# A change to a kernel

A Trainium2 kernel in raw Bass. Each change is traced through the code before it is run; then its result is given, and at the end why.

## The inputs

From the reference program:

~~~python
kernel_name = 'mk_gnn_preln_d4_gnn_r16_a962d7'
~~~

The reference program's inputs, by name, type and shape:

~~~text
x: float32 [6250, 128]
src: int32 [100000]
dst: int32 [100000]
edge_attr_3: float32 [100000, 3]
L0_gnn_W1: float32 [128, 128]
L0_gnn_b1: float32 [128]
L0_gnn_W2: float32 [128, 128]
L0_gnn_b2: float32 [128]
L2_gnn_W: float32 [128, 128]
L2_gnn_b: float32 [128]
L3_gnn_W1: float32 [131, 128]
L3_gnn_b1: float32 [128]
L3_gnn_W2: float32 [128, 128]
L3_gnn_b2: float32 [128]
L3_gnn_gamma: float32 [128]
L3_gnn_beta: float32 [128]
~~~

## The kernel

This version passes the check below. Parts that the changes do not touch are left out, as marked.

~~~python
import math
import concourse.bass as bass
from concourse import mybir
from contextlib import ExitStack
P = 128
N_NODES = 6250
N_EDGES = 100000
D_EDGE = 3
TILES = 4
CHUNK = TILES * P
CHUNKS = math.ceil(N_EDGES / CHUNK)
DST_ROW = CHUNK // 2
DST_ROWS = CHUNKS * CHUNK // DST_ROW
BLOCKS = math.ceil(N_NODES / P)
GROUP = 4
NB = math.ceil(BLOCKS / GROUP) * GROUP
GROUPS = NB // GROUP
STEPS = CHUNKS + BLOCKS - 1
RING = 7
LAG = 3
PIECES = 4
PIECE = NB // PIECES
NORM_GROUPS = 6
UNROLL = 4
LONG = 12
HOTS = 4
CAPS = 8
CAP_DIM = P // CAPS
LN_EPS = 1e-5
FAR = 2 * RING
# ... lines 31 to 33 left out
CONV1, CONV2, CAPS1, CAPS2, CAPS3, MEAN, EDGE = range(7)
PASSES = range(7)
GATHERS = (CONV1, CONV2, CAPS1, MEAN, EDGE)
SLOTS = {CONV1: FAR, CONV2: FAR, CAPS1: RING, CAPS2: RING, CAPS3: RING, MEAN: FAR, EDGE: FAR}
def uses_before(p, j, kind):
    return sum(CHUNKS // SLOTS[g] for g in kind if g < p and j < SLOTS[g])
def build(nc, x_in, src_in, dst_in, dst_rows_in, row_last_in, last_row_in, last_col_in, attr_in, w1, b1, w2, b2, w_mean, b_mean,
          w_edge, b_edge, w_out, b_out, gamma, beta, out):
    fp32, bf16, i32 = mybir.dt.float32, mybir.dt.bfloat16, mybir.dt.int32
    ALU = mybir.AluOpType
    ACT = mybir.ActivationFunctionType
    AX = mybir.AxisListType.X
    ds = bass.ds
    ctx = ExitStack()
    with ctx:
        def sb(name, shape, dt=fp32):
            return ctx.enter_context(nc.sbuf_tensor(name, shape, dt))
        def psum(name, shape, dt=fp32):
            return ctx.enter_context(nc.psum_tensor(name, shape, dt))
        def sem(name):
            return ctx.enter_context(nc.semaphore(name))
        x = sb("x", [P, NB, P])
        h = sb("h", [P, NB, P])
        acc = sb("acc", [P, NB, P])
# ... lines 58 to 65 left out
        wide = sb("wide", [P, 2, GROUP, P])
# ... lines 67 to 75 left out
        ring = sb("ring", [P, RING, TILES * P])
        onehot = sb("onehot", [P, HOTS, TILES, P])
        hots = sb("hots", [P, HOTS, 2, TILES * P], bf16)
        zu = sb("zu", [P, 2, TILES * P])
        wide_o = zu[:, :, :].rearrange("p i (t f) -> p i t f", f=P)
        logit = sb("logit", [P, 2, TILES * CAPS])
        prob = sb("prob", [P, 2, TILES * CAPS])
        prob_n = sb("prob_n", [P, 2, TILES * CAPS])
        psums = sb("psums", [P, 2, TILES])
        msg = sb("msg", [P, 2, TILES * P])
        attr_c = sb("attr_c", [P, 2, TILES * D_EDGE])
        attr_t = sb("attr_t", [TILES * D_EDGE, 2, P])
        last_row = sb("last_row", [1, CHUNKS], i32)
        last_col = sb("last_col", [P, 2], i32)
        iota = sb("iota", [P, 256])
        iota_c = sb("iota_c", [P, 2])
        key_row = sb("key_row", [1, CHUNKS], i32)
# ... lines 93 to 97 left out
        before = sb("before", [P, 2, 256])
# ... lines 99 to 113 left out
        WM = sb("WM", [P, P])
        WE = sb("WE", [P, P])
        WE_attr = sb("WE_attr", [TILES * D_EDGE, TILES, P])
        WO = sb("WO", [P, P])
        B1 = sb("B1", [P, P])
        B2 = sb("B2", [P, P])
        BM = sb("BM", [P, P])
        BE = sb("BE", [P, P])
        BO = sb("BO", [P, P])
        GA = sb("GA", [P, P])
        BT = sb("BT", [P, P])
# ... lines 125 to 133 left out
        tables = {p: nc.dram_tensor(f"table{p}", [NB * P, P], fp32, kind="Internal").ap() for p in GATHERS}
        hot_rows = nc.dram_tensor("hot_rows", [STEPS, P, 2 * TILES * P], bf16, kind="Internal").ap()
        z_rows = nc.dram_tensor("z_rows", [CHUNKS, P, TILES * P], fp32, kind="Internal").ap()
# ... lines 137 to 160 left out
        landed = sem("landed")
        slot_free = sem("slot_free")
        hot_ready = sem("hot_ready")
        hot16_ready = sem("hot16_ready")
        hots_saved = [sem(f"hots_saved{k}") for k in range(HOTS)]
        hots_loaded = [sem(f"hots_loaded{k}") for k in range(HOTS)]
        share_ready = sem("share_ready")
        share_seen = sem("share_seen")
        turned = sem("turned")
        hot_t_ready = sem("hot_t_ready")
        u_ready = sem("u_ready")
        zu_ready = sem("zu_ready")
        logit_ready = sem("logit_ready")
        prob_ready = sem("prob_ready")
# ... lines 175 to 179 left out
        msg_ready = sem("msg_ready")
        step_summed = sem("step_summed")
# ... lines 182 to 207 left out
        ENGINE = mybir.EngineType
        BY_TABLE = "the staircase's chunks and steps lie in these ranges for every sorted dst"
        def chunks_of(engine, s0, n):
            return nc.values_load_multi_w_load_instructions(
                chunk_tab[0:1, ds(s0, n)], engines=[engine], min_val=0, max_val=CHUNKS - 1,
                skip_runtime_bounds_check_because=BY_TABLE)[1]
        def in_range(value):
            return value & 255
        def block_of(s, chunk):
            return ((s + 0) - chunk).with_bounds(min_val=0, max_val=BLOCKS - 1)
        def ring_at(chunk, p=CAPS1):
            return (chunk % SLOTS[p]) * (TILES * P)
        def ring_of(p):
            return far_flat if SLOTS[p] == FAR else ring_flat
        def slot(p, j):
            return ring_of(p)[:, j * TILES * P:(j + 1) * TILES * P]
        class Step:
            def __init__(self, s0, k, at):
                self.s0, self.k, self.at = s0, k, at
                self.fixed = isinstance(s0, int)
            def __add__(self, c):
                return self.at(self.k + c)
            def __sub__(self, c):
                return self.at(self.k - c)
            def in_rounds(self, each, c):
                c += self.k // UNROLL * each
                if self.fixed:
                    return self.s0 // UNROLL * each + c
                return self.at((each, c))
            def back(self, d):
                return Step(self.s0, self.k - d, self.at)
        def steps_from(eng, s0, n=UNROLL):
            values = {}
            def at(c):
                if isinstance(s0, int):
                    return s0 + c
                if c not in values:
                    if isinstance(c, tuple):
                        values[c] = eng.snap(s0 * (c[0] // UNROLL) + c[1])
                    else:
                        values[c] = eng.snap(s0 + c)
                return values[c]
            return [Step(s0, k, at) for k in range(n)]
        def over_steps(eng, engine, body, lag, unroll=UNROLL):
            def rounds(s0, first, n):
                chunks = chunks_of(engine, s0 if first else s0 - UNROLL, n if first else UNROLL + n)
                off = 0 if first else UNROLL
                for k, s in enumerate(steps_from(eng, s0, n)):
                    body(s, k, lambda d, k=k: chunks[off + k - d], lambda d, k=k: not first or k >= d)
            assert (STEPS - UNROLL) % unroll == 0
            rounds(0, True, UNROLL)
            with eng.Fori(0, (STEPS - UNROLL) // unroll) as g:
                rounds(g * unroll + UNROLL, False, unroll)
            if lag:
                chunks = chunks_of(engine, STEPS - UNROLL, UNROLL)
                for k, s in enumerate(steps_from(eng, STEPS, lag)):
                    body(s, k, lambda d, k=k: chunks[UNROLL + k - d], lambda d, k=k: d > k)
        assert GROUPS % 2 == 1 and UNROLL % HOTS == 0
        def message(eng, buf, chunk, shares):
            return eng.tensor_tensor(
                msg[:, buf, :].rearrange("p (c d) -> p c d", d=CAP_DIM),
                ring_flat[:, ds(ring_at(chunk), TILES * P)].rearrange("p (c d) -> p c d", d=CAP_DIM),
                prob_n[:, shares, :].unsqueeze(2).to_broadcast([P, TILES * CAPS, CAP_DIM]), ALU.mult)
        def hots_there(s, n):
            return s.in_rounds(16, 16 * (1 + (n - 1) * (STEPS // HOTS)))
        SUM_LAG = {CAPS1: 2, CAPS2: 3, CAPS3: 3}
        def piece(buf, q):
            return buf[:, q * PIECE:(q + 1) * PIECE]
        def group_block(buf, g, t):
            return buf[:, ds(g * GROUP, GROUP), :][:, t, :]
        row_last_i = wide_t[:, 0, :, :].rearrange("p t f -> p (t f)").bitcast(i32)[:, 0:DST_ROWS]
        row_last = wide_t[:, 1, :, :].rearrange("p t f -> p (t f)")[:, 0:DST_ROWS]
        less_rows = h[:, :, :].rearrange("p b f -> p (b f)").bitcast(bf16)
        less = onehot[:, :, :, :].rearrange("p k t f -> p (k t f)").bitcast(bf16)
        def near(b):
            half, at = divmod(b, NB // 2)
            place = acc[:, :, :].rearrange("p b f -> p (b f)") if half == 0 else \
                tmp.rearrange("p b f -> p (b f)")
            return place[:, at * DST_ROW:(at + 1) * DST_ROW].bitcast(i32)
        SPLIT_ORDER = sorted(((i, q) for i in range(3) for q in range(PIECES)),
                             key=lambda iq: (2 * iq[0] + iq[1], -iq[0]))
        PART_ORDER = [iq for iq in SPLIT_ORDER if iq[0] < 2]
        CUTS = [(g, min(g + 4, GROUPS)) for g in range(0, GROUPS, 4)]
        NORMED = [0, NORM_GROUPS, 2 * NORM_GROUPS, 3 * NORM_GROUPS, 3 * NORM_GROUPS + GROUPS]
        BIAS = [(B1, b1), (B2, b2), (BM, b_mean), (BE, b_edge), (BO, b_out), (GA, gamma), (BT, beta)]
        N_W = 16 * (5 + TILES + len(BIAS) + 1)
# ... lines 294 to 336 left out
                def publish(j, q, p=p, there_sems=there_sems, per_chunk=per_chunk, same_kind=same_kind):
                    sp.wait_ge(there_sems[j], (q + 1) * per_chunk + uses_before(p, j, same_kind) * per_chunk)
                    sp.sem_inc(landed, 1)
                def free(key, j, q, p=p):
                    if p == CAPS1:
                        sp.wait_ge(z_saved[j], (q + 1) * 16)
                        sp.sem_inc(z_seen, 1)
                    sp.wait_ge(step_summed, in_range(key) + (1 + STEPS * p))
                    sp.sem_inc(slot_free, 1)
                def keys_of(c0, n):
                    return nc.values_load_multi_w_load_instructions(
                        key_row[0:1, ds(c0, n)], engines=[ENGINE.SP], min_val=0,
                        max_val=STEPS - 1, skip_runtime_bounds_check_because=BY_TABLE)[1]
                def far_round(q, first):
                    c0 = q * FAR
                    for half in range(2):
                        frees = not first or half
                        if frees:
                            keys = keys_of(c0 + (half - 1) * RING, RING)
                        for j in range(RING):
                            publish(half * RING + j, q)
                            if frees:
                                free(keys[j], None, None)
# ... lines 360 to 398 left out
        def _(pool):
            nc.gpsimd.memset(WE_attr[:, :, :], 0.0).then_inc(consts_ready, 1)
            nc.gpsimd.iota(iota[:, :], pattern=[[1, 256]], base=0, channel_multiplier=0,
                           allow_small_or_imprecise_dtypes=True).then_inc(consts_ready, 1)
            nc.gpsimd.iota(node_id[:, :], pattern=[[P, NB]], base=0, channel_multiplier=1,
                           allow_small_or_imprecise_dtypes=True).then_inc(consts_ready, 1)
            nc.gpsimd.iota(iota_c[:, :], pattern=[[P, 2]], base=0, channel_multiplier=1,
                           allow_small_or_imprecise_dtypes=True).then_inc(consts_ready, 1)
            nc.gpsimd.memset(ones[:, :], 1.0).then_inc(consts_ready, 1)
            nc.gpsimd.memset(next_row[:, :], 0.0).then_inc(ident_ready, 1)
            nc.gpsimd.memset(next_block[:, :], 0.0).then_inc(ident_ready, 1)
            nc.gpsimd.memset(ident[:, :], 0.0).then_inc(ident_ready, 1)
            nc.gpsimd.memset(ident16[:, :], 0.0).then_inc(ident_ready, 1)
            pool.wait_ge(ident_ready, 4)
            for m, base in ((ident, 0), (ident16, 0), (next_row, -1), (next_block, P - 1)):
                nc.gpsimd.affine_select(out=m[:, :], in_=m[:, :], compare_op=ALU.not_equal, fill=1.0,
                                        base=base, pattern=[[-1, P]], channel_multiplier=1)\
                  .then_inc(ident_ready, 1)
            for q in range(PIECES):
                pool.wait_ge(rows_found, q + 1)
                for b in range(q * PIECE, (q + 1) * PIECE):
                    nc.gpsimd.indirect_dma_start(
                        out=near(b), out_offset=None, in_=dst_rows_in,
                        in_offset=bass.IndirectOffsetOnAxis(ap=found_i[:, b:b + 1], axis=0))\
                      .then_inc(near_in[q], 16)
            pool.wait_ge(src_loaded, 16)
            def stage(r, half, n):
                nc.gpsimd.tensor_copy(rows_idx[:, half, 0:n, :].rearrange("p j t -> p (j t)"),
                                      src[:, ds(r * (n * TILES), n * TILES)]).then_inc(idx_staged, 1)
            def messages(m):
                G = STEPS * (CAPS1 + m)
                def body(s, k, chunk, have):
                    pool.wait_ge(step_summed, s + (G - 1))
                    pool.wait_ge(share_ready, s + (G + 1))
                    pool.sem_inc(share_seen, 1)
                    message(nc.gpsimd, k % 2, chunk(0), k % 2).then_inc(msg_ready, 1)
                over_steps(pool, ENGINE.Pool, body, 0, LONG)
            for n, p in enumerate(GATHERS):
                before_this = CHUNKS * p
                slots, rounds = SLOTS[p], CHUNKS // SLOTS[p]
                staged_before = sum(CHUNKS // SLOTS[g] for g in GATHERS[:n])
                def round_of(r, half, first, last, p=p, before_this=before_this, slots=slots,
                             staged_before=staged_before):
                    pool.wait_ge(idx_staged, r + (1 + staged_before))
                    pool.sem_inc(idx_seen, 1)
                    for j in range(slots):
                        if not first:
                            pool.wait_ge(slot_free, r * slots + (before_this + j + 1 - slots))
                            pool.sem_inc(free_seen, 1)
                        if j == slots - 1 and not last:
# ... lines 449 to 455 left out
                if before_this:
                    pool.wait_ge(slot_free, before_this)
                stage(0, 0, slots)
                pool.wait_ge(table_stored, 16 * len(CUTS) * (n + 1))
                round_of(0, 0, True, False)
                round_of(1, 1, False, False)
# ... lines 462 to 466 left out
                if p == CAPS1:
                    for m in (1, 2):
                        messages(m)
            pool.wait_ge(slot_free, CHUNKS * EDGE + 1)
            nc.gpsimd.tensor_tensor(x[:, :, :], x[:, :, :], BT[:, :].unsqueeze(1).to_broadcast([P, NB, P]),
                                    ALU.add).then_inc(beta_added, 1)
        @block.tensor
        def _(pe):
# ... lines 475 to 483 left out
            nc.tensor.matmul(ps_b[:, 0:NB], lhsT=next_block[:, :], rhs=first_edge[:, 1:NB + 1],
                             start=False, stop=True).then_inc(next_first, 1)
            pe.wait_ge(w_loaded, N_W)
            def node_product(m, weights):
                base = GROUPS * m
                def turn(g, i):
                    pe.wait_ge(node_in, g + (base + 1))
                    for t in range(GROUP):
                        last = nc.tensor.transpose(node_tp[i][:, t * P:(t + 1) * P], wide[:, i, t, :],
                                                   ident[:, :])
                    last.then_inc(node_turned, 1)
                def multiply(g, i):
                    pe.wait_ge(node_t, g + (base + 1))
                    if not (isinstance(g, int) and g + base < 2):
                        pe.wait_ge(node_out, g + (base - 1))
                    for t in range(GROUP):
                        last = nc.tensor.matmul(node_prod[i][:, t * P:(t + 1) * P],
                                                lhsT=wide_t[:, i, t, :], rhs=weights[:, :],
                                                start=True, stop=True)
                    last.then_inc(node_mm, 1)
# ... lines 504 to 514 left out
            def sum_step(s, k, p, rows, sums=ps_sum):
                pe.wait_ge(hot_ready, s + (1 + STEPS * p))
                if not (s.fixed and s + STEPS * p < len(sums)):
                    pe.wait_ge(step_added, s + (STEPS * p + 1 - len(sums)))
                for t in range(TILES):
                    last = nc.tensor.matmul(sums[k % len(sums)][:, 0:P], lhsT=onehot[:, k % HOTS, t, :],
                                            rhs=rows(t), start=(t == 0), stop=(t == TILES - 1))
                last.then_inc(step_summed, 1)
            def plain_pass(p):
                def body(s, k, chunk, have):
                    pe.wait_ge(landed, in_range(chunk(0)) + (1 + CHUNKS * p))
                    rows = ring_of(p)[:, ds(ring_at(chunk(0), p), TILES * P)]
                    sum_step(s, k, p, lambda t: rows[:, t * P:(t + 1) * P], plain_sums)
                over_steps(pe, ENGINE.PE, body, 0)
            def caps_pass(n, p):
                G = STEPS * p
                lag = SUM_LAG[p]
                def body(s, k, chunk, have):
                    if have(0):
                        if p == CAPS1:
                            pe.wait_ge(hot16_ready, s + (G + 1))
                            for t in range(TILES):
                                last = nc.tensor.transpose(ps_t[k % 2][:, t * P:(t + 1) * P],
                                                           hots[:, k % HOTS, 0, t * P:(t + 1) * P],
                                                           ident16[:, :])
                            last.then_inc(turned, 1)
                            pe.wait_ge(hot_t_ready, s + (G + 1))
                        else:
                            pe.wait_ge(hots_loaded[k % HOTS], hots_there(s, n))
                        if p > CAPS1 or have(2):
                            pe.wait_ge(zu_ready, s + (G - 1))
                        parts = parts_flat[:, ds(block_of(s, chunk(0)) * (3 * P), 3 * P)]
                        for t in range(TILES):
                            for i in range(3):
                                last = nc.tensor.matmul(
                                    ps_u[k % 2][:, t * P:(t + 1) * P],
                                    lhsT=hots[:, k % HOTS, 1, t * P:(t + 1) * P],
                                    rhs=parts[:, i * P:(i + 1) * P], start=(i == 0), stop=(i == 2))
                        last.then_inc(u_ready, 1)
                    if have(lag):
                        pe.wait_ge(msg_ready, s + (G + 1 - lag))
                        sum_step(s.back(lag), k - lag, p,
                                 lambda t: msg[:, (k - lag) % 2, t * P:(t + 1) * P])
                over_steps(pe, ENGINE.PE, body, lag, UNROLL if p == CAPS1 else LONG)
            def edge_pass():
                G = STEPS * EDGE
                def body(s, k, chunk, have):
                    if have(0):
                        pe.wait_ge(attr_ready, s + (G + 1))
                        nc.tensor.transpose(ps_a[0:TILES * D_EDGE, 0:P], attr_c[:, k % 2, :],
                                            ident[:, :]).then_inc(attr_turned, 1)
                        pe.wait_ge(attr_t_ready, s + (G + 1))
                        if have(2):
                            pe.wait_ge(pre_ready, s + (G - 1))
                        nc.tensor.matmul(ps_u[k % 2][:, :], lhsT=attr_t[:, k % 2, :],
                                         rhs=WE_attr_flat, start=True, stop=True).then_inc(attr_mm, 1)
                    if have(2):
                        pe.wait_ge(msg_ready, s + (G - 1))
                        sum_step(s.back(2), k - 2, EDGE, lambda t: msg[:, k % 2, t * P:(t + 1) * P])
                over_steps(pe, ENGINE.PE, body, 2)
# ... lines 575 to 592 left out
        def _(act):
            roots = [0]
            def root(buf):
                roots[0] += 1
                act.wait_ge(root_in, roots[0])
                nc.scalar.activation(buf, buf, ACT.Sqrt).then_inc(root_out, 1)
            def node_product(m, ahead=None):
                base = GROUPS * m
                def one(g, i):
                    act.wait_ge(node_turned, g + (base + 1))
                    if not (isinstance(g, int) and g + base < 2):
                        act.wait_ge(node_mm, g + (base - 1))
                    nc.scalar.activation(wide_t[:, i, :, :].rearrange("p t f -> p (t f)"), node_tp[i][:, :],
                                         ACT.Copy).then_inc(node_t, 1)
                if ahead is None:
                    ahead = lambda g: None
# ... lines 609 to 621 left out
            def norm_rows(source, to, func=ACT.Relu, groups=NORM_GROUPS):
                root(small[:, 2, :])
                norms[0] += 1
                act.wait_ge(moments_ready, norms[0])
                if not groups:
                    return
                with act.Fori(0, groups) as g:
                    norm_group(source, to, func, g)
            def norm_group(source, to, func, g):
                for t in range(GROUP):
                    last = nc.scalar.activation(group_block(to, g, t), group_block(source, g, t), func,
                                                bias=group_block(shift_cols, g, t),
                                                scale=group_block(rstd_cols, g, t))
                last.then_inc(blocks_normed, 1)
# ... lines 636 to 638 left out
                def squares(q):
                    nc.scalar.activation(piece(tmp, q), piece(buf, q), ACT.Square).then_inc(squared, 1)
                def roots_of(q):
                    act.wait_ge(caps_summed, PIECES * n + q + 1)
                    cols = caps_sq[:, q * PIECE * CAPS:(q + 1) * PIECE * CAPS]
                    nc.scalar.activation(cols, cols, ACT.Sqrt).then_inc(caps_rooted, 1)
# ... lines 645 to 670 left out
            for n, p in enumerate((CAPS1, CAPS2, CAPS3)):
                G = STEPS * p
                def load(s, k):
                    act.dma_start(hots[:, k % HOTS, :, :].rearrange("p i n -> p (i n)"),
                                  hot_rows[ds(s + 0, 1), :, :].rearrange("s p n -> (s p) n"))\
                       .then_inc(hots_loaded[k % HOTS], 16)
                def save(s, k):
                    act.wait_ge(hot_t_ready, s + (G + 1))
                    act.dma_start(hot_rows[ds(s + 0, 1), :, :].rearrange("s p n -> (s p) n"),
                                  hots[:, k % HOTS, :, :].rearrange("p i n -> p (i n)"))\
                       .then_inc(hots_saved[k % HOTS], 16)
                def body(s, k, have, first=False, n=n, p=p, G=G):
                    if have(0) and p == CAPS1:
                        if not first:
                            act.wait_ge(hots_saved[k % HOTS], s.in_rounds(16, 0))
                        act.wait_ge(hot_ready, s + (G + 1))
                        nc.scalar.activation(hots[:, k % HOTS, 0, :],
                                             onehot[:, k % HOTS, :, :].rearrange("p t f -> p (t f)"),
                                             ACT.Copy).then_inc(hot16_ready, 1)
                        if have(1):
                            save(s.back(1), k - 1)
                        act.wait_ge(turned, s + (G + 1))
                        nc.scalar.activation(hots[:, k % HOTS, 1, :], ps_t[k % 2][:, :], ACT.Copy)\
                          .then_inc(hot_t_ready, 1)
                    if have(1):
                        act.wait_ge(logit_ready, s + G)
                        nc.scalar.activation(prob[:, (k - 1) % 2, :], logit[:, (k - 1) % 2, :], ACT.Exp)\
                          .then_inc(prob_ready, 1)
                    if p != CAPS1 and have(1):
                        act.wait_ge(hots_loaded[(k - 1) % HOTS], hots_there(s.back(1), n))
                        act.wait_ge(step_summed, s + (G - HOTS))
                        nc.scalar.activation(onehot[:, (k - 1) % HOTS, :, :].rearrange("p t f -> p (t f)"),
                                             hots[:, (k - 1) % HOTS, 0, :], ACT.Copy).then_inc(hot_ready, 1)
                        if not (s.fixed and s + 3 >= STEPS):
                            act.wait_ge(hot_ready, s + G)
                            load(s.back(-3), k + 3)
                if p != CAPS1:
                    if p == CAPS2:
                        for k in range(HOTS):
                            act.wait_ge(hots_saved[k], 16 * (STEPS // HOTS))
                    for k, s in enumerate(steps_from(act, 0)):
                        load(s, k)
# ... lines 713 to 729 left out
            G = STEPS * EDGE
            def body(s, k, have):
                if have(0):
                    act.wait_ge(attr_turned, s + (G + 1))
                    nc.scalar.activation(attr_t[:, k % 2, :], ps_a[0:TILES * D_EDGE, 0:P], ACT.Copy)\
                      .then_inc(attr_t_ready, 1)
                if have(1):
                    act.wait_ge(pre_ready, s + G)
                    if have(3):
                        act.wait_ge(step_summed, s + (G - 2))
                    nc.scalar.activation(msg[:, (k - 1) % 2, :], zu[:, (k - 1) % 2, :], ACT.Gelu)\
                      .then_inc(msg_ready, 1)
            for k, s in enumerate(steps_from(act, 0)):
                body(s, k, lambda d, k=k: k >= d)
# ... lines 744 to 750 left out
        def _(dve):
            links = [0]
            V = nc.vector
            def link(ins):
                links[0] += 1
                ins.then_inc(chain, 1)
                dve.wait_ge(chain, links[0])
            def each_group(body, first=0):
                with dve.Fori(first, GROUPS) as g:
                    for t in range(GROUP):
                        last = body(g, t)
                    last.then_inc(chain, 1)
                links[0] += GROUPS - first
                dve.wait_ge(chain, links[0])
            roots = [0]
            def root():
                roots[0] += 1
                dve.wait_ge(root_out, roots[0])
            def per_row(rows, shape):
                return rows.unsqueeze(2).to_broadcast(shape)
            def per_feature(tile, n):
                return tile[:, :].unsqueeze(1).to_broadcast([P, n, P])
            def moments(buf, g, t):
                return V.bn_stats(group_block(stats, g, t), group_block(buf, g, t))
# ... lines 775 to 802 left out
                def first(g, i):
                    if not (isinstance(g, int) and g + base < 2):
                        dve.wait_ge(node_turned, g + (base - 1))
                    prepare(g, wide[:, i, :, :]).then_inc(node_in, 1)
                def second(g, i):
                    dve.wait_ge(node_mm, g + (base + 1))
                    finish(g, node_prod[i][:, :].rearrange("p (t f) -> p t f", f=P), wide_o[:, i, :, :])\
                        .then_inc(node_out, 1)
                    if moments_of is not None and not (isinstance(g, int) and g == 0):
                        dve.wait_ge(node_out, g + base)
                        for t in range(GROUP):
                            moments(moments_of, g - 1, t)
# ... lines 815 to 830 left out
            def mark(done):
                V.tensor_scalar(small[:, 7, 0:1], small[:, 6, 0:1], 1.0, None, ALU.mult)\
                 .then_inc(done, 1)
            def blocks(buf, g):
                return buf[:, ds(g * GROUP, GROUP), :]
            def rows(buf, g):
                return per_row(buf[:, ds(g * GROUP, GROUP)], [P, GROUP, P])
            pairs = sem("pairs")
            def pair_in(g, ins, m_base):
                ins.then_inc(pairs, 1)
                dve.wait_ge(pairs, g + (m_base + 1))
            def hot(s, k, chunk, p):
                row0 = s + 0
                if not (s.fixed and s + STEPS * p < HOTS):
                    dve.wait_ge(step_summed, s + (STEPS * p + 1 - HOTS))
                V.scalar_tensor_tensor(out=onehot[:, k % HOTS, :, :],
                                       in0=per_row(dst[:, ds(chunk * TILES, TILES)], [P, TILES, P]),
                                       scalar=minus_row0[:, ds(row0, 1)],
                                       in1=iota[:, 0:P].unsqueeze(1).to_broadcast([P, TILES, P]),
                                       op0=ALU.add, op1=ALU.is_equal).then_inc(hot_ready, 1)
            def add_step(s, k, chunk, p, sums=ps_sum):
                place = block_of(s, chunk) * P
                if not s.fixed:
                    place = dve.snap(place)
                at = ds(place, P)
                dve.wait_ge(step_summed, s + (STEPS * p + 1))
                if not (s.fixed and s + STEPS * p == 0):
                    dve.wait_ge(step_added, s + STEPS * p)
                V.tensor_tensor(acc_flat[:, at], sums[k % len(sums)][:, 0:P], acc_flat[:, at], ALU.add)\
                 .then_inc(step_added, 1)
            def plain_pass(p):
                ahead = len(plain_sums) - 1
                def body(s, k, chunk, have):
                    if have(0):
                        hot(s, k, chunk(0), p)
                    if have(ahead):
                        add_step(s.back(ahead), k - ahead, chunk(ahead), p, plain_sums)
                over_steps(dve, ENGINE.DVE, body, ahead)
                dve.wait_ge(step_added, STEPS * (p + 1))
# ... lines 870 to 926 left out
            def scale_in(g, into):
                return V.tensor_tensor(into, blocks(acc, g), rows(dinv, g), ALU.mult)
            def conv1_out(g, product, scratch):
                pair_in(g, V.tensor_tensor(scratch, product, per_feature(B1, GROUP), ALU.add), 0)
                return V.tensor_tensor(blocks(acc, g), scratch, rows(dinv, g), ALU.mult)
# ... lines 932 to 935 left out
            def conv2_out(g, product, scratch):
                pair_in(g, V.tensor_tensor(scratch, product, per_feature(B2, GROUP), ALU.add), GROUPS)
                return V.tensor_tensor(blocks(x, g), blocks(x, g), scratch, ALU.add)
            node_product(1, scale_in, conv2_out, x)
            layernorm(x, h)
            def norm_caps(n, buf):
                def sums(q):
                    dve.wait_ge(squared, PIECES * n + q + 1)
                    V.tensor_reduce(cols(q), piece(tmp, q).rearrange("p b (c d) -> p (b c) d", d=CAP_DIM),
                                    AX, ALU.add).then_inc(caps_summed, 1)
                def cols(q):
                    return caps_sq[:, q * PIECE * CAPS:(q + 1) * PIECE * CAPS]
                def divide(q):
                    dve.wait_ge(caps_rooted, PIECES * n + q + 1)
                    link(V.tensor_scalar(cols(q), cols(q), 1e-12, None, ALU.max))
                    link(V.reciprocal(cols(q), cols(q)))
                    caps = piece(buf, q).rearrange("p b (c d) -> p (b c) d", d=CAP_DIM)
                    V.tensor_tensor(caps, caps, per_row(cols(q), [P, PIECE * CAPS, CAP_DIM]), ALU.mult)\
                     .then_inc(caps_normed, 1)
# ... lines 955 to 960 left out
            def make_parts(n, source):
                for i, q in PART_ORDER:
                    dve.wait_ge(part_out, len(PART_ORDER) * n + PART_ORDER.index((i, q)) + 1)
                    if i == 0:
                        to, rest = piece(acc, q), piece(source, q)
                    else:
                        dve.wait_ge(rest_out, len(PART_ORDER) * n + PART_ORDER.index((0, q)) + 1)
                        to, rest = piece(u_parts, q)[:, :, 2, :], piece(acc, q)
                    V.tensor_tensor(to, rest, piece(u_parts, q)[:, :, i, :], ALU.subtract)\
                     .then_inc(rest_out, 1)
            def caps_pass(n, p):
                G = STEPS * p
                lag = SUM_LAG[p] + 1
                def body(s, k, chunk, have):
                    one, two = (k - 1) % 2, (k - 2) % 2
                    def sum_exps():
                        dve.wait_ge(prob_ready, s + (G - 1))
                        V.tensor_reduce(psums[:, two, :],
                                        prob[:, two, :].rearrange("p (t c) -> p t c", c=CAPS), AX, ALU.add)\
                         .then_inc(exp_summed, 1)
                    def invert():
                        dve.wait_ge(exp_summed, s + (G - 1))
                        V.reciprocal(psums[:, two, :], psums[:, two, :]).then_inc(exp_inverted, 1)
                    def share():
                        dve.wait_ge(exp_inverted, s + (G - 1))
                        if p != CAPS1 and have(4):
                            dve.wait_ge(msg_ready, s + (G - 3))
                        V.tensor_tensor(prob_n[:, two, :].rearrange("p (t c) -> p t c", c=CAPS),
                                        prob[:, two, :].rearrange("p (t c) -> p t c", c=CAPS),
                                        per_row(psums[:, two, :], [P, TILES, CAPS]), ALU.mult)\
                         .then_inc(share_ready, 1)
                    if have(0) and p == CAPS1:
                        hot(s, k, chunk(0), p)
                    if have(2) and p == CAPS1:
                        sum_exps()
                    if have(1):
                        place = ring_at(chunk(1))
                        if not s.fixed:
                            place = dve.snap(place)
                        dve.wait_ge(landed, in_range(chunk(1)) + (1 + CHUNKS * p))
                        dve.wait_ge(u_ready, s + G)
                        V.tensor_tensor(zu[:, one, :], ps_u[one][:, :],
                                        ring_flat[:, ds(place, TILES * P)], ALU.mult)\
                         .then_inc(zu_ready, 1)
                    if have(2) and p != CAPS1:
                        sum_exps()
                    if have(2):
                        invert()
                    if have(1):
                        dve.wait_ge(zu_ready, s + G)
                        V.tensor_reduce(logit[:, one, :],
                                        zu[:, one, :].rearrange("p (c d) -> p c d", d=CAP_DIM), AX, ALU.add)\
                         .then_inc(logit_ready, 1)
                    if have(2):
                        share()
                    if p != CAPS1 and s.fixed and s.s0 == 0 and k == 2:
                        dve.wait_ge(acc_started, PIECES * (n + 1))
                    if have(lag):
                        add_step(s.back(lag), k - lag, chunk(lag), p)
                    if have(2) and p == CAPS1:
                        dve.wait_ge(share_ready, s + (G - 1))
                        message(V, two, chunk(2), two).then_inc(msg_ready, 1)
                over_steps(dve, ENGINE.DVE, body, lag, UNROLL if p == CAPS1 else LONG)
                dve.wait_ge(step_added, STEPS * (p + 1))
            exp_summed = sem("exp_summed")
            exp_inverted = sem("exp_inverted")
            for done in (zu_ready, logit_ready, msg_ready, share_ready, exp_summed, exp_inverted):
                dve.sem_inc(done, STEPS * CAPS1)
            mark(caps_in)
            norm_caps(0, h)
            make_parts(0, h)
            for n, p in enumerate((CAPS1, CAPS2, CAPS3)):
# ... lines 1033 to 1047 left out
            def mean_in(g, into):
                return V.tensor_tensor(into, blocks(acc, g), rows(rdeg, g), ALU.mult)
            def mean_out(g, product, scratch):
                pair_in(g, V.tensor_tensor(scratch, product, per_feature(BM, GROUP), ALU.add), 2 * GROUPS)
                return V.scalar_tensor_tensor(out=blocks(x, g), in0=scratch, scalar=0.0, in1=blocks(x, g),
                                              op0=ALU.max, op1=ALU.add)
            node_product(2, mean_in, mean_out, x)
            layernorm(None, h)
            def whole_in(source):
                return lambda g, into: V.tensor_scalar(into, blocks(source, g), 1.0, None, ALU.mult)
            def normed_in(g, into):
                dve.wait_ge(blocks_normed, g + (NORMED[3] + 1))
                return whole_in(h)(g, into)
            def edge_rows(g, product, scratch):
                return V.tensor_tensor(blocks(acc, g), product, per_feature(BE, GROUP), ALU.add)
# ... lines 1063 to 1071 left out
            G = STEPS * EDGE
# ... lines 1073 to 1091 left out
            def out_rows(g, product, scratch):
                return V.tensor_tensor(blocks(h, g), blocks(h, g), product, ALU.add)
# ... lines 1094 to 1103 left out
def kernel(**inputs):
# ... lines 1105 to 1109 left out
    def by_chunk(a, fill):
        padded = np.full((CHUNKS * CHUNK,) + a.shape[1:], fill, a.dtype)
        padded[:N_EDGES] = a
        return padded.reshape(CHUNKS, P, -1).transpose(1, 0, 2).reshape(P, -1)
# ... lines 1114 to 1134 left out
    args = [nc.dram_tensor(k, v.shape, mybir.dt.from_np(v.dtype), kind="ExternalInput").ap()
            for k, v in arrays.items()]
    out = nc.dram_tensor("out", [P, NB * P], mybir.dt.float32, kind="ExternalOutput").ap()
# ... lines 1138 to 1141 left out
~~~

## The check

Each version is built for the chip and then run in the instruction-level simulator with its race detector on. The run must end, and the outputs must be finite and agree with the reference within bounds. A version can fail by a data race, a semaphore race, a deadlock, NaN or inf, wrong values, a read of memory that it has not written, or a refusal by the build. The simulator fills memory that was never written with NaN and refuses most reads of bytes that still belong to an earlier tile.

## Change 1, to the kernel above

~~~diff
--- before.py
+++ after.py
@@ -79,10 +79,11 @@
         zu = sb("zu", [P, 2, TILES * P])
         wide_o = zu[:, :, :].rearrange("p i (t f) -> p i t f", f=P)
         logit = sb("logit", [P, 2, TILES * CAPS])
-        prob = sb("prob", [P, 2, TILES * CAPS])
+        prob = sb("prob", [P, HOTS, TILES * CAPS])
         prob_n = sb("prob_n", [P, 2, TILES * CAPS])
-        psums = sb("psums", [P, 2, TILES])
+        psums = sb("psums", [P, HOTS, TILES])
         msg = sb("msg", [P, 2, TILES * P])
+        msgs = [msg[:, 0, :], msg[:, 1, :], *(wide[:, i, :, :].rearrange("p t f -> p (t f)") for i in range(2))]
         attr_c = sb("attr_c", [P, 2, TILES * D_EDGE])
         attr_t = sb("attr_t", [TILES * D_EDGE, 2, P])
         last_row = sb("last_row", [1, CHUNKS], i32)
@@ -164,6 +165,10 @@
         hot16_ready = sem("hot16_ready")
         hots_saved = [sem(f"hots_saved{k}") for k in range(HOTS)]
         hots_loaded = [sem(f"hots_loaded{k}") for k in range(HOTS)]
+        exp_summed = sem("exp_summed")
+        exp_inverted = sem("exp_inverted")
+        pair_summed = sem("pair_summed")
+        pair_inverted = sem("pair_inverted")
         share_ready = sem("share_ready")
         share_seen = sem("share_seen")
         turned = sem("turned")
@@ -265,12 +270,12 @@
         assert GROUPS % 2 == 1 and UNROLL % HOTS == 0
         def message(eng, buf, chunk, shares):
             return eng.tensor_tensor(
-                msg[:, buf, :].rearrange("p (c d) -> p c d", d=CAP_DIM),
+                msgs[buf].rearrange("p (c d) -> p c d", d=CAP_DIM),
                 ring_flat[:, ds(ring_at(chunk), TILES * P)].rearrange("p (c d) -> p c d", d=CAP_DIM),
                 prob_n[:, shares, :].unsqueeze(2).to_broadcast([P, TILES * CAPS, CAP_DIM]), ALU.mult)
         def hots_there(s, n):
             return s.in_rounds(16, 16 * (1 + (n - 1) * (STEPS // HOTS)))
-        SUM_LAG = {CAPS1: 2, CAPS2: 3, CAPS3: 3}
+        SUM_LAG = {CAPS1: 2, CAPS2: 4, CAPS3: 4}
         def piece(buf, q):
             return buf[:, q * PIECE:(q + 1) * PIECE]
         def group_block(buf, g, t):
@@ -427,11 +432,17 @@
                                       src[:, ds(r * (n * TILES), n * TILES)]).then_inc(idx_staged, 1)
             def messages(m):
                 G = STEPS * (CAPS1 + m)
+                pairs_before = STEPS // 2 * (m - 1)
                 def body(s, k, chunk, have):
-                    pool.wait_ge(step_summed, s + (G - 1))
+                    pool.wait_ge(pair_inverted, s.in_rounds(UNROLL // 2, k % UNROLL // 2 + (1 + pairs_before)))
+                    nc.gpsimd.tensor_tensor(prob_n[:, k % 2, :].rearrange("p (t c) -> p t c", c=CAPS),
+                                            prob[:, k % HOTS, :].rearrange("p (t c) -> p t c", c=CAPS),
+                                            psums[:, k % HOTS, :].unsqueeze(2).to_broadcast([P, TILES, CAPS]),
+                                            ALU.mult).then_inc(share_ready, 1)
                     pool.wait_ge(share_ready, s + (G + 1))
                     pool.sem_inc(share_seen, 1)
-                    message(nc.gpsimd, k % 2, chunk(0), k % 2).then_inc(msg_ready, 1)
+                    pool.wait_ge(step_summed, s + (G + 1 - HOTS))
+                    message(nc.gpsimd, k % HOTS, chunk(0), k % 2).then_inc(msg_ready, 1)
                 over_steps(pool, ENGINE.Pool, body, 0, LONG)
             for n, p in enumerate(GATHERS):
                 before_this = CHUNKS * p
@@ -529,6 +540,7 @@
             def caps_pass(n, p):
                 G = STEPS * p
                 lag = SUM_LAG[p]
+                slots = 2 if p == CAPS1 else HOTS
                 def body(s, k, chunk, have):
                     if have(0):
                         if p == CAPS1:
@@ -554,7 +566,7 @@
                     if have(lag):
                         pe.wait_ge(msg_ready, s + (G + 1 - lag))
                         sum_step(s.back(lag), k - lag, p,
-                                 lambda t: msg[:, (k - lag) % 2, t * P:(t + 1) * P])
+                                 lambda t: msgs[(k - lag) % slots][:, t * P:(t + 1) * P])
                 over_steps(pe, ENGINE.PE, body, lag, UNROLL if p == CAPS1 else LONG)
             def edge_pass():
                 G = STEPS * EDGE
@@ -692,18 +704,22 @@
                         act.wait_ge(turned, s + (G + 1))
                         nc.scalar.activation(hots[:, k % HOTS, 1, :], ps_t[k % 2][:, :], ACT.Copy)\
                           .then_inc(hot_t_ready, 1)
+                    if have(0) and p != CAPS1:
+                        act.wait_ge(hots_loaded[k % HOTS], hots_there(s, n))
+                        act.wait_ge(step_summed, s + (G + 1 - HOTS))
+                        nc.scalar.activation(onehot[:, k % HOTS, :, :].rearrange("p t f -> p (t f)"),
+                                             hots[:, k % HOTS, 0, :], ACT.Copy).then_inc(hot_ready, 1)
+                        if not (s.fixed and s + HOTS >= STEPS):
+                            act.wait_ge(u_ready, s + (G + 1))
+                            act.wait_ge(hot_ready, s + (G + 1))
+                            load(s.back(-HOTS), k)
                     if have(1):
                         act.wait_ge(logit_ready, s + G)
-                        nc.scalar.activation(prob[:, (k - 1) % 2, :], logit[:, (k - 1) % 2, :], ACT.Exp)\
+                        if p != CAPS1:
+                            act.wait_ge(msg_ready, s + (G - HOTS))
+                        slots = 2 if p == CAPS1 else HOTS
+                        nc.scalar.activation(prob[:, (k - 1) % slots, :], logit[:, (k - 1) % 2, :], ACT.Exp)\
                           .then_inc(prob_ready, 1)
-                    if p != CAPS1 and have(1):
-                        act.wait_ge(hots_loaded[(k - 1) % HOTS], hots_there(s.back(1), n))
-                        act.wait_ge(step_summed, s + (G - HOTS))
-                        nc.scalar.activation(onehot[:, (k - 1) % HOTS, :, :].rearrange("p t f -> p (t f)"),
-                                             hots[:, (k - 1) % HOTS, 0, :], ACT.Copy).then_inc(hot_ready, 1)
-                        if not (s.fixed and s + 3 >= STEPS):
-                            act.wait_ge(hot_ready, s + G)
-                            load(s.back(-3), k + 3)
                 if p != CAPS1:
                     if p == CAPS2:
                         for k in range(HOTS):
@@ -971,6 +987,7 @@
             def caps_pass(n, p):
                 G = STEPS * p
                 lag = SUM_LAG[p] + 1
+                pairs_before = STEPS // 2 * (n - 1)
                 def body(s, k, chunk, have):
                     one, two = (k - 1) % 2, (k - 2) % 2
                     def sum_exps():
@@ -983,12 +1000,29 @@
                         V.reciprocal(psums[:, two, :], psums[:, two, :]).then_inc(exp_inverted, 1)
                     def share():
                         dve.wait_ge(exp_inverted, s + (G - 1))
-                        if p != CAPS1 and have(4):
-                            dve.wait_ge(msg_ready, s + (G - 3))
                         V.tensor_tensor(prob_n[:, two, :].rearrange("p (t c) -> p t c", c=CAPS),
                                         prob[:, two, :].rearrange("p (t c) -> p t c", c=CAPS),
                                         per_row(psums[:, two, :], [P, TILES, CAPS]), ALU.mult)\
                          .then_inc(share_ready, 1)
+                    def sum_pair():
+                        at = (k - 3) % HOTS
+                        dve.wait_ge(prob_ready, s + (G - 1))
+                        dve.wait_ge(share_ready, s + (G - 5))
+                        V.tensor_reduce(psums[:, at:at + 2, :],
+                                        prob[:, at:at + 2, :].rearrange("p i (t c) -> p i t c", c=CAPS),
+                                        AX, ALU.add).then_inc(pair_summed, 1)
+                    def invert_pair():
+                        at = (k - 3) % HOTS
+                        dve.wait_ge(pair_summed, s.in_rounds(UNROLL // 2, k % UNROLL // 2 + pairs_before))
+                        V.reciprocal(psums[:, at:at + 2, :], psums[:, at:at + 2, :]).then_inc(pair_inverted, 1)
+                    def logits():
+                        if have(1):
+                            dve.wait_ge(zu_ready, s + G)
+                            if p != CAPS1:
+                                dve.wait_ge(prob_ready, s + (G - 2))
+                            V.tensor_reduce(logit[:, one, :],
+                                            zu[:, one, :].rearrange("p (c d) -> p c d", d=CAP_DIM), AX, ALU.add)\
+                             .then_inc(logit_ready, 1)
                     if have(0) and p == CAPS1:
                         hot(s, k, chunk(0), p)
                     if have(2) and p == CAPS1:
@@ -1002,28 +1036,28 @@
                         V.tensor_tensor(zu[:, one, :], ps_u[one][:, :],
                                         ring_flat[:, ds(place, TILES * P)], ALU.mult)\
                          .then_inc(zu_ready, 1)
-                    if have(2) and p != CAPS1:
-                        sum_exps()
-                    if have(2):
+                    if have(2) and p == CAPS1:
                         invert()
-                    if have(1):
-                        dve.wait_ge(zu_ready, s + G)
-                        V.tensor_reduce(logit[:, one, :],
-                                        zu[:, one, :].rearrange("p (c d) -> p c d", d=CAP_DIM), AX, ALU.add)\
-                         .then_inc(logit_ready, 1)
-                    if have(2):
+                    if p == CAPS1:
+                        logits()
+                    if have(2) and p == CAPS1:
                         share()
                     if p != CAPS1 and s.fixed and s.s0 == 0 and k == 2:
                         dve.wait_ge(acc_started, PIECES * (n + 1))
+                    whole_pair = p != CAPS1 and k % 2 and have(2) and have(3)
+                    if whole_pair:
+                        sum_pair()
                     if have(lag):
                         add_step(s.back(lag), k - lag, chunk(lag), p)
+                    if whole_pair:
+                        invert_pair()
+                    if p != CAPS1:
+                        logits()
                     if have(2) and p == CAPS1:
                         dve.wait_ge(share_ready, s + (G - 1))
                         message(V, two, chunk(2), two).then_inc(msg_ready, 1)
                 over_steps(dve, ENGINE.DVE, body, lag, UNROLL if p == CAPS1 else LONG)
                 dve.wait_ge(step_added, STEPS * (p + 1))
-            exp_summed = sem("exp_summed")
-            exp_inverted = sem("exp_inverted")
             for done in (zu_ready, logit_ready, msg_ready, share_ready, exp_summed, exp_inverted):
                 dve.sem_inc(done, STEPS * CAPS1)
             mark(caps_in)
~~~

### Trace

1. Inventory of the diff.
 - `prob` and `psums` grow from 2 to `HOTS` = 4 slots. `msgs` names two `msg` slots plus the two `wide` halves.
 - `exp_summed` and `exp_inverted` move up, and `pair_summed` and `pair_inverted` are new.
 - `message` writes `msgs[buf]`. `SUM_LAG` for CAPS2 and CAPS3 goes from 3 to 4.
 - Pool's `messages` now computes `prob_n` after a `pair_inverted` wait, and its `step_summed` wait loosens to `s + (G + 1 - HOTS)`.
 - PE `caps_pass` reads `msgs[(k - lag) % slots]`.
 - ACT moves the one-hot copy and reload to `have(0)`, and Exp writes one of 4 `prob` slots after a `msg_ready` wait.
 - DVE gains `sum_pair`, `invert_pair` and `logits`; in CAPS2 and CAPS3 it no longer runs `sum_exps`, `invert` or `share`.

2. Numbers. CHUNKS = 196, BLOCKS = 49, STEPS = 244. CAPS1, CAPS2, CAPS3 are p = 2, 3, 4, so G = 488, 732, 976. With `LONG` = 12, `over_steps` runs steps 0..3 fixed, then 20 trips of 12, then `lag` tail steps. Space: `prob` grows by 2·32·4 = 256 bytes per partition and `psums` by 32; `msgs` is only views.

3. CAPS1. ACT uses `slots = 2`, DVE uses `two` in {0, 1}, `message(V, two, ...)` writes `msgs[0]` or `msgs[1]`, and PE uses `slots = 2`. The order `sum_exps`, zu, `invert`, `logits`, `share` is the old one. The lag stays 2 on PE and 3 on DVE. Nothing changes there.

4. ACT in CAPS2. The copy for step s writes `onehot[s % 4]` after `act.wait_ge(step_summed, s + (G + 1 - HOTS))`, so the sum of step s-4 is done with that slot. The reload into `hots[:, k % HOTS]` waits on `u_ready` s+G+1 (PE has read half 1) and on `hot_ready` s+G+1 (the copy has read half 0). At s = 240 the tail guard stops loads only for fixed steps, and the dynamic loop ends at s = 243. Steps 240..243 lie inside the loop and would load rows 244..247 of `hot_rows`, which has `STEPS` = 244 rows. ACT's own driver is left out (lines 713 to 729), so how it peels the last steps is not visible, and nothing is concluded here.

5. Exp of step s-1 goes to slot (s-1) % 4 and waits for `msg_ready` s+G-4, the message of step s-5, which used that slot. Pool's message follows its own `share_ready` wait, so the previous reader of the slot has finished. `logit[one]` is rewritten after `prob_ready` s+G-2, the Exp of step s-3. Both close.

6. Does the new Pool wait grow with the loop? The wait is `s.in_rounds(UNROLL // 2, k % UNROLL // 2 + (1 + pairs_before))`, with `each` = 2. For fixed steps it gives `self.s0 // UNROLL * each + c`: step 0 gives 1 and step 2 gives 2, both right. For a dynamic step, `in_rounds` returns `self.at((each, c))`, and `at` computes `eng.snap(s0 * (c[0] // UNROLL) + c[1])`. Here `c[0] // UNROLL` = 2 // 4 = 0. The older caller passes 16, and 16 // 4 = 4 is right for it. With 2 the term in s0 vanishes.

7. Trips by hand for CAPS2 (`pairs_before` = 0). Step 4 (s0 = 4, k = 0) should wait for 3 pairs and waits for 1. Step 15 (k = 11) should wait for 8 and waits for 6. Step 136 (s0 = 136, k = 0) should wait for 69 and waits for 1. Step 232 should wait for 117 and waits for 1.

8. Does another wait order Pool's read of `prob[:, k % HOTS]` and `psums[:, k % HOTS]`? Before the share of step s, Pool last waited `step_summed` (s-1)+G+1-4, so only step s-5's sum is known done. That says nothing of Exp for step s, nor of the pair's `V.reciprocal`. At step 4 Pool has passed pair 2 (step 2 needed it), which DVE inverts at its step 5. Pair 3, holding steps 4 and 5, is summed at DVE step 7 into `psums[0:2]`. Pool may read slot 0 before, during or after that. The read is unordered with ACT's write of `prob` and with DVE's writes of `psums`. DVE's `share_ready` s+G-5 wait orders only the older reads.

9. `invert_pair` uses the same helper. At dynamic step 5 (k = 1) it should wait `pair_summed` 2 and gets 0 + `pairs_before` = 0. So the reciprocal follows its own reduce with no effective wait, `add_step` alone between them. The Trainium skill's Vector engine page warns that the pipeline drain does not make a same-engine read-after-write safe without a semaphore. An intervening op hid it in the measurement there, but no wait expresses the order.

10. Does the lag fit `over_steps`? DVE takes `lag = SUM_LAG[p] + 1` = 5, while a dynamic round loads only UNROLL = 4 earlier chunks. At s0 = 4, k = 0, `have(5)` is `not first or ...` = True, so `add_step(s.back(5), ...)` runs for step -1. `chunk(5)` is `chunks[4 + 0 - 5]` = `chunks[-1]`, the chunk of step 15. `block_of` becomes -1 minus that chunk, negative, although declared within 0 and 48. The address falls before `acc_flat`.

11. That stray add also miscounts. Its wait `step_summed` ≥ 732 is already met, it reads `ps_sum` slot (-5) % 2 = 1, and it raises `step_added` to 733 before step 0 has been added. PE's step 3 then needs `step_added` ≥ 735 + 1 - 2 = 734, which step 0's add now reaches, so PE may write `ps_sum[1]` while DVE still has to read step 1 there. PE's step 1 write to `ps_sum[1]` needs only 732, so it is unordered with the stray read. These are PSUM races, and a collision on one bank is a hardware error by the Trainium skill's PSUM page. In each later trip k = 0 also picks the wrong block.

12. PE's own lag of 4 fits: at s0 = 4, k = 0 the summed step is 0, in `msgs[0]`, after `msg_ready` 733. Pool's write of slot s % 4 waits for step s-4's sum. That buffer rotation holds.

13. Weighing. Two independent faults stand in printed lines: the pair waits that stay constant in the loop, and the step -1 add that makes `step_added` one too many. Both leave reads and writes of SBUF and PSUM unordered on every schedule. The negative block could instead be met first as an access out of bounds, or by the build if it checks the range; whether either checks it is not visible. Wrong values would follow if no detector spoke. The forecast is a data race during CAPS2.

Verdict before the run: it fails with a data race (chance of passing: 3 in 100).

### Result

The version was refused by the build.

~~~text
AssertionError: register address 0xf680 for acc decodes to partition 0, byte -6656 of its row (128 partitions x 26624 bytes at 0x11080): outside the tile (a partition offset encoded as tile base + flat offset lands here)
~~~

## Trying a fix

Step 10 found this: chunk 12 of step 15, read for step -1, gives block -13, the message's byte -6656 at 512 bytes a block. DVE's lag must stay within `UNROLL`; the constant pair waits of steps 6 and 9 need their round count too.

~~~diff
--- before.py
+++ after.py
@@ -242,5 +242,5 @@
             def back(self, d):
                 return Step(self.s0, self.k - d, self.at)
-        def steps_from(eng, s0, n=UNROLL):
+        def steps_from(eng, s0, n=UNROLL, turns=None):
             values = {}
             def at(c):
@@ -249,5 +249,6 @@
                 if c not in values:
                     if isinstance(c, tuple):
-                        values[c] = eng.snap(s0 * (c[0] // UNROLL) + c[1])
+                        base = s0 * (c[0] // UNROLL) if turns is None else turns * c[0]
+                        values[c] = eng.snap(base + c[1])
                     else:
                         values[c] = eng.snap(s0 + c)
@@ -255,13 +256,13 @@
             return [Step(s0, k, at) for k in range(n)]
         def over_steps(eng, engine, body, lag, unroll=UNROLL):
-            def rounds(s0, first, n):
+            def rounds(s0, first, n, turns=None):
                 chunks = chunks_of(engine, s0 if first else s0 - UNROLL, n if first else UNROLL + n)
                 off = 0 if first else UNROLL
-                for k, s in enumerate(steps_from(eng, s0, n)):
+                for k, s in enumerate(steps_from(eng, s0, n, turns)):
                     body(s, k, lambda d, k=k: chunks[off + k - d], lambda d, k=k: not first or k >= d)
             assert (STEPS - UNROLL) % unroll == 0
             rounds(0, True, UNROLL)
             with eng.Fori(0, (STEPS - UNROLL) // unroll) as g:
-                rounds(g * unroll + UNROLL, False, unroll)
+                rounds(g * unroll + UNROLL, False, unroll, g * (unroll // UNROLL) + 1)
             if lag:
                 chunks = chunks_of(engine, STEPS - UNROLL, UNROLL)
@@ -987,5 +988,5 @@
             def caps_pass(n, p):
                 G = STEPS * p
-                lag = SUM_LAG[p] + 1
+                lag = min(SUM_LAG[p] + 1, UNROLL)
                 pairs_before = STEPS // 2 * (n - 1)
                 def body(s, k, chunk, have):
~~~

At lag 4 the first loop add is step 0 and the tail needs only four saved chunks. The sum of step s-4 needs a pair inverted by DVE step s-1, so no wait cycle appears. `turns` makes Pool wait for 3 pairs at step 4 and DVE for 2 at step 5. Remaining risks are registers for the new counts, the left-out ACT driver's last loads and unseen uses of `wide`. A pass is more likely than not. Chance of passing: 77 in 100.

The patched version passed the check.

The run confirms that a DVE lag of 4 with per-round pair counts passes; it was not run on a chip. The first message is cured, while the pair-wait hunks were never tested alone. A lag of 5 would need a longer prologue, look-back and tail window in `over_steps`. Given up is DVE's one-step slack behind PE's lag. `steps_from` without `turns` still divides 2 by 4 for a dynamic step, but no printed caller reaches it with 2.

## Why change 1 failed

The message gives the rule that decides: a register address must decode inside its tensor, and declared bounds do not make it so. `over_steps` fixes four steps and keeps four earlier chunks, so its largest safe lag is `UNROLL`. Before the change `SUM_LAG[p] + 1` was 4 in CAPS2 and CAPS3: k = 0 of the first trip read `chunks[0]` for step 0.

On a chip. The build refuses this version, so no program exists and nothing reaches a chip.

The trace in hindsight. Step 13 went wrong. It ranked the races first and left the address aside: "whether either checks it is not visible". Step 10 already had the negative block against printed bounds of 0 and 48, certain at s0 = 4. An address before `acc` needs no interleaving to be wrong, so it deserved first place. Step 10 could also have put a number on it: about 16 edges per node make step 15 hold a chunk near 12, hence a block near -13.

Step 11's extra count is real by the code: DVE adds 245 times for 244 steps. Its "slot (-5) % 2" and its `step_added` sums assume two `ps_sum` buffers, a length not printed. No run reached its races.

Steps 6 to 9 named a second fault, the pair waits frozen because 2 // 4 = 0. The arithmetic holds, but no run showed it: the build stopped first, and the patched version mends both faults at once.

Step 4 placed steps 240..243 inside a dynamic loop although ACT's driver is not printed. The kernel before the change has a like guard, `s.fixed and s + 3 >= STEPS`, which acts only if that driver runs the last steps as fixed ones. The patched version leaves the new guard as it is and passes.

To carry over. When a pipeline lag is raised, check it against the loop helper's prologue and look-back window: a lag above the prologue gives a negative step, and a lag above the window gives a Python index that wraps to the end of the list. A register address certain to leave its tile should rank above races that follow from the same line.
